# A change to a kernel

A Trainium2 kernel in raw Bass. Each change is traced through the code before it is run; then its result is given, and at the end why.

## The inputs

From the reference program:

~~~python
kernel_name = 'mk_seq_preln_d2_jaxref_r8_6e454f'
~~~

The reference program's inputs, by name, type and shape:

~~~text
L0_attn_x: float32 [8, 512, 128]
L0_attn_Wq: float32 [128, 128]
L0_attn_bq: float32 [128]
L0_attn_Wk: float32 [128, 128]
L0_attn_bk: float32 [128]
L0_attn_Wv: float32 [128, 128]
L0_attn_bv: float32 [128]
L0_attn_Wo: float32 [128, 128]
L0_attn_bo: float32 [128]
L0_attn_W1: float32 [128, 512]
L0_attn_b1: float32 [512]
L0_attn_W2: float32 [512, 128]
L0_attn_b2: float32 [128]
L0_attn_g1: float32 [128]
L0_attn_beta1: float32 [128]
L0_attn_g2: float32 [128]
L0_attn_beta2: float32 [128]
L0_ffn_Wr: float32 [128, 16]
L0_ffn_br: float32 [16]
L0_ffn_W1: float32 [16, 128, 512]
L0_ffn_b1: float32 [16, 512]
L0_ffn_W2: float32 [16, 512, 128]
L0_ffn_b2: float32 [16, 128]
L1_attn_w_qkv: float32 [384, 128]
L1_attn_b_qkv: float32 [384]
L1_attn_w1_write: float32 [64, 128]
L1_attn_w2_write: float32 [64, 128]
L1_attn_w1_read: float32 [64, 128]
L1_attn_w2_read: float32 [64, 128]
L1_attn_w_out: float32 [128, 128]
L1_attn_b_out: float32 [128]
L1_attn_decay_logits: float32 [16]
L1_attn_bias_scale: float32 [16]
L1_ffn_router_w: float32 [8, 128]
L1_ffn_w1: float32 [8, 512, 128]
L1_ffn_b1: float32 [8, 512]
L1_ffn_w2: float32 [8, 128, 512]
L1_ffn_b2: float32 [8, 128]
~~~

## The kernel

This version passes the check below. Parts that the changes do not touch are left out, as marked.

~~~python
from contextlib import ExitStack
import numpy as np
import concourse.bass as bass
from concourse import mybir
F32 = mybir.dt.float32
BF16 = mybir.dt.bfloat16
I32 = mybir.dt.int32
ALU = mybir.AluOpType
ACT = mybir.ActivationFunctionType
AX_X = mybir.AxisListType.X
P = 128
D = 128
B, S = 8, 512
T = S // P
H = 16
HD = D // H
QUAD = 4
# ... lines 18 to 21 left out
PARTS = 3
PAIRS = PARTS * PARTS
STACK = PAIRS * HD
KR0 = 96
def sem(signal):
    return signal[0]
def per_turn(signal):
    return signal[1]
def turn(signal, i, n):
    return signal[0], i * signal[1] + (n + signal[2])
def over(ap, axis, n):
    shape = list(ap.shape)
# ... lines 34 to 46 left out
def build(nc, ins, out, phases="ABCD"):
    ctx = ExitStack()
    with ctx:
        def sb(name, shape, dt=F32):
            return ctx.enter_context(nc.sbuf_tensor(name, shape, dt))
        def dram(name, shape, dt):
            return nc.dram_tensor(name, shape, dt).ap()
        X = sb("X", [P, B * T, D])
        ident = sb("ident", [P, P])
# ... lines 56 to 58 left out
        XN = sb("XN", [P, T, D])
        YN = sb("YN", [P, T, D])
        YT = sb("YT", [P, S])
# ... lines 62 to 86 left out
def load_inputs(nc, ins, c):
    loaded, made = c["loaded"], c["made"]
    with nc.Block() as block:
# ... lines 90 to 94 left out
        def _(pool):
# ... lines 96 to 99 left out
            pool.affine_select(out=c["ident"][:, :], in_=c["ident"][:, :], compare_op=ALU.not_equal, fill=1.0,
                               base=0, pattern=[[-1, P]], channel_multiplier=1)
def spread(rows):
    return rows[:, :].unsqueeze(1).to_broadcast([rows.shape[0], H, S])
# ... lines 104 to 127 left out
def stack_left(sp, stack, row, width, parts_d, signal, head=0):
# ... lines 129 to 136 left out
def stack_right(sp, stack, row, width, parts_d, signal, head=0):
# ... lines 138 to 140 left out
def layer0_attention(nc, ins, c):
    with ExitStack() as ctx:
        def sb(name, shape, dt=F32):
            return ctx.enter_context(nc.sbuf_tensor(name, shape, dt))
        signals, flags = [], []
        def sig(name, per=1, start=1):
            signals.append((ctx.enter_context(nc.semaphore(f"a_{name}")), per, start))
            return signals[-1]
# ... lines 149 to 151 left out
        X, XN, YN, YT, ident = c["X"], c["XN"], c["YN"], c["YT"], c["ident"]
# ... lines 153 to 163 left out
        QS = sb("a_QS", [P, H, S], BF16)
        KS = sb("a_KS", [P, H, S], BF16)
        zero = sb("a_zero", [2, S], BF16)
        one = sb("a_one", [2, S], BF16)
        V = sb("a_V", [P, T, H, 32])
        M = sb("a_M", [P, T, H])
        mh = sb("a_mh", [QUAD, 2, S], BF16)
        ml = sb("a_ml", [QUAD, 2, S], BF16)
# ... lines 172 to 186 left out
        ST = [ctx.enter_context(nc.psum_tensor(f"a_ST{n}", [P, 2, S], F32)) for n in range(2)]
        PV = ctx.enter_context(nc.psum_tensor("a_PV", [P, S], F32))
        TB = ctx.enter_context(nc.psum_tensor("a_TB", [P, S], F32))
        NQ = H // QUAD
        UQ = 2 * QUAD
        UNITS = NQ * UQ
        weights, const, vmade = flag("weights"), flag("const"), flag("vmade")
# ... lines 194 to 206 left out
        mturned, mhigh, mlow = sig("mturned", NQ), sig("mhigh", NQ), sig("mlow", NQ)
        mstacked = sig("mstacked", 32 * NQ, 33)
        scored, exped = sig("scored", UNITS), sig("exped", UNITS, 2)
# ... lines 210 to 264 left out
        def _(sp):
# ... lines 266 to 290 left out
            def stack(i, n):
                first = 2 * QUAD * n
                hs, s = slice(first, first + 2 * QUAD), sem(stacked[n])
# ... lines 294 to 298 left out
            def stack_max(i, g):
                for n, (m, part_made) in enumerate(((mh, mhigh), (ml, mlow))):
                    sp.wait_ge(*turn(part_made, i, g + 1))
                    sp.dma_start(QS[STACK + n:STACK + n + 1, QUAD * g:QUAD * g + QUAD, :], m[:, g % 2, :]
                                 ).then_inc(sem(mstacked), 16)
# ... lines 304 to 319 left out
            sp.wait_ge(*turn(mstacked, B, 0 - 32))
        @block.gpsimd
        def _(pool):
            prime(pool, signals)
            pool.memset(zero[:, :], 0.0).then_inc(const, 1)
            pool.memset(one[:, :], 1.0).then_inc(const, 1)
            pool.wait_ge(weights, block_weights)
# ... lines 327 to 364 left out
        def _(act):
            act.wait_ge(weights, block_weights)
# ... lines 367 to 371 left out
            def split(i, z, n):
                if n == 0:
                    act.wait_ge(*turn(summed, i, z + 1))
                    act.wait_ge(*turn((q_stored, k_stored)[z], i, 0))
                    act.activation(part[:, z, 0, :], rot[:, z, 0, :], ACT.Copy).then_inc(sem(cast), 1)
                else:
                    act.wait_ge(*turn(rest, i, 2 * z + 1))
                    act.activation(part[:, z, 1, :], rot[:, z, 1, :], ACT.Copy).then_inc(sem(cast), 1)
            def minus_max(i, g):
                act.wait_ge(*turn(mturned, i, g + 1))
                act.wait_ge(*turn(mstacked, i, 32 * (g - 1)))
                act.activation(mh[:, g % 2, :], TB[0:QUAD, :], ACT.Copy, scale=-1.0).then_inc(sem(mhigh), 1)
            def tail_at(i, tab):
                act.wait_ge(*turn(at_turned, i, 1))
                act.activation(ATT[:, :], bank(tab, ("at", -1, 0))[:, :], ACT.Copy).then_inc(sem(attT), 1)
# ... lines 387 to 412 left out
            def run(i, tail, prep, tab):
                for u in range(UNITS):
                    act.wait_ge(*turn(scored, i, u + 1))
                    act.wait_ge(*turn(pv, i, u // QUAD - 1))
                    act.activation(PT[:, u % 8, :, :], ST[u % 2][:, :, :], ACT.Exp).then_inc(sem(exped), 1)
# ... lines 418 to 427 left out
        def _(dve):
            dve.memset(QS[64:96, :, :], 0.0).then_inc(const, 1)
            dve.memset(KS[64:96, :, :], 0.0).then_inc(const, 1)
            dve.memset(V[:, :, :, :], 0.0).then_inc(vmade, 1)
            dve.wait_ge(vmade, 1)
            dve.memset(V[:, :, :, HD:HD + 1], 1.0).then_inc(vmade, 1)
            dve.wait_ge(weights, block_weights)
# ... lines 435 to 437 left out
            def rotate(i, n, tab):
                dve.wait_ge(*turn(projected, i, n + 1))
                dve.wait_ge(*turn(rest, i, 0))
                dve.scalar_tensor_tensor(rot[:, n // 2, n % 2, :], bank(tab, ("projected", 1, n))[:, :], cols[:, n:n + 1],
                                         rope[:, n, :], ALU.add, ALU.mult).then_inc(sem(roped), 1)
# ... lines 443 to 495 left out
            def minus_max(i, g):
                dve.wait_ge(*turn(mhigh, i, g + 1))
                dve.scalar_tensor_tensor(ml[:, g % 2, :], TB[0:QUAD, :], -1.0, mh[:, g % 2, :], ALU.mult,
                                         ALU.subtract).then_inc(sem(mlow), 1)
# ... lines 500 to 505 left out
            def run(i, tail, prep, tab):
                for u in range(UNITS):
# ... lines 508 to 528 left out
                    dve.reciprocal(rec[:, :, :], heads[:, :, :, HD]).then_inc(sem(inv), 1)
                    dve.wait_ge(*turn(inv, i, g + 1))
                    dve.wait_ge(*turn(at_turned, i, 0))
                    dve.tensor_tensor(AT[:, :, 32 * g:32 * g + 32].rearrange("p t (j e) -> p t j e", e=HD),
                                      heads[:, :, :, 0:HD], widen(rec[:, :, :], HD), ALU.mult).then_inc(sem(attn), 1)
# ... lines 534 to 538 left out
            dve.wait_ge(*turn(added, B, 0))
        @block.tensor
        def _(pe):
            pe.wait_ge(weights, block_weights)
# ... lines 543 to 607 left out
            def logits(i, tab, batch, n):
                h, t = n // T, n % T
                if n % (2 * QUAD * T) == 0:
                    pe.wait_ge(*turn(stacked[h // QUAD // 2], i + batch, 16 * (PARTS + 2)))
# ... lines 612 to 633 left out
            def turn_values(i, g, more):
                pe.wait_ge(*turn(pvcopied, i, g + 1))
                pe.wait_ge(*turn(attn, i, g))
                pe.wait_ge(*turn(mlow, i, g + 2 if more else NQ))
# ... lines 638 to 640 left out
            def scores(i, u):
                w, j = u // QUAD, u % QUAD
                h = QUAD * (w // 2) + j
                if u % UQ == 0:
                    pe.wait_ge(*turn(mstacked, i, 32 * (w // 2 + 1)))
# ... lines 646 to 650 left out
                last.then_inc(sem(scored), 1)
# ... lines 652 to 657 left out
            def run(i, tail, prep, tab):
                for u in range(UNITS):
# ... lines 660 to 668 left out
                    if u % UQ in (QUAD, QUAD + 1):
                        values(i, 2 * g, (u % UQ - QUAD,))
                    if u % UQ == UQ - 1:
                        more = prep or g < NQ - 1
                        if more:
# ... lines 674 to 677 left out
                        turn_values(i, g, more)
# ... lines 679 to 681 left out
            for use in CLOSING:
                tail_step(use, B, closing)
PAST = 6
# ... lines 685 to 693 stand in the diff
            return ctx.enter_context(nc.sbuf_tensor(f"c_{name}", shape, dt))
        signals, flags = [], []
        def sig(name, per=1, start=1):
            signals.append((ctx.enter_context(nc.semaphore(f"c_{name}")), per, start))
            return signals[-1]
# ... lines 699 to 701 left out
        X, XN, ident = c["X"], c["XN"], c["ident"]
# ... lines 703 to 712 left out
        ramp = sb("ramp", [P, P + 4])
        table_of_decays = sb("table", [P, H, P])
        expo = sb("expo", [P, 4, H])
# ... lines 716 to 724 stand in the diff
        power = sb("power", [P, 2, T * H])
        three_halves = sb("three_halves", [P, 2, T * H])
        halved = sb("halved", [P, 2, T * H], I32)
        qk = sb("qk", [P, 2, S])
        rem = sb("rem", [P, 2, S])
        QS = sb("QS", [P, H, QC], BF16)
        KS = sb("KS", [P, H, S], BF16)
        QI = sb("QI", [PAIRS * PAST, H, S], BF16)
        KI = sb("KI", [PAIRS * PAST, H, S], BF16)
        V = sb("V", [P, T, H, 32])
        inc = sb("inc", [P, S])
# ... lines 736 to 743 stand in the diff
        line = sb("line", [P, 2, T, LINES])
        flat = LP[:, :, :].rearrange("p t n -> p (t n)")
        LQ = flat[:, 0:6 * LINES].rearrange("p (t n) -> p t n", n=LINES)
# ... lines 747 to 751 left out
        q_d = nc.dram_tensor("c_q", [PARTS, P, QC], BF16).ap()
        k_d = nc.dram_tensor("c_k", [PARTS, P, S], BF16).ap()
        r_d = nc.dram_tensor("c_r", [PARTS, LINES, S], BF16).ap()
        w_d = nc.dram_tensor("c_w", [PARTS, LINES, S], BF16).ap()
        rd_d = nc.dram_tensor("c_rd", [PARTS, LINES, QC], BF16).ap()
        wd_d = nc.dram_tensor("c_wd", [PARTS, LINES, S], BF16).ap()
        FB = [ctx.enter_context(nc.psum_tensor(f"c_F{n}", [P, S], F32)) for n in range(4)]
        ST = ctx.enter_context(nc.psum_tensor("c_ST", [P, 2, S], F32))
        PV = ctx.enter_context(nc.psum_tensor("c_PV", [P, S], F32))
        TB = ctx.enter_context(nc.psum_tensor("c_TB", [P, S], F32))
        NQ = H // QUAD
# ... lines 763 to 769 stand in the diff
        norm = norm_signals(sig, 1)
        turned, xT = sig("turned"), sig("xT")
        made_qk, projected = sig("made_qk", 2), sig("projected", 2)
# ... lines 773 to 781 left out
        stored = [sig("stored0", 16 * 6), sig("stored1", 16 * 3)]
        stacked = [sig(f"stacked{n}", 16 * STACKS) for n in range(NQ // 2)]
        passed = sig("passed", NQ // 2 + 4)
# ... lines 785 to 797 stand in the diff
                   "past31": (maxed, lambda n: 4 * n + 2), "past2": (maxed, lambda n: 4 * n + 3),
                   "at": (attT, lambda n: 1), "wo": (added, lambda n: 1)}
        banks = {"turned": 0, "qk": 1, "v": 2, "points": 0, "line": 1, "inc": 0, "diag": 1, "past31": 2, "past2": 3,
                 "at": 2, "wo": 3}
# ... lines 802 to 806 left out
        PLAN = ([(TAIL_AT, ("at", -1, 0)), (WO_AT, ("wo", -1, 0)), (TURNED_AT, ("turned", 1, 0))]
                + [(u, ("qk", 1, n)) for n, u in enumerate(QK_AT)] + [(u, ("points", 1, n)) for n, u in enumerate(POINTS_AT)]
                + [(u, ("line", 1, n)) for n, u in enumerate(LINE_AT)])
        EXTRA = {u: [use for at, use in PLAN if at == u] for u in range(UNITS)}
# ... lines 811 to 845 left out
        def turns(eng, run):
# ... lines 847 to 849 left out
            run(B - 1, True, False, last_turn)
# ... lines 851 to 856 left out
        def _(sp):
            sp.dma_start(WQ[:, :], ins["c_qkv"]).then_inc(weights, 16)
            sp.dma_start(WO[:, :], ins["c_wo"]).then_inc(weights, 16)
            sp.dma_start(WR[:, :], ins["c_read"]).then_inc(weights, 16)
            sp.dma_start(WW[:, 0, :], ins["c_write1"]).then_inc(weights, 16)
            sp.dma_start(WW[:, 1, :], ins["c_write2"]).then_inc(weights, 16)
            sp.dma_start(cols[:, :], ins["c_cols"]).then_inc(weights, 16)
            sp.dma_start(dec[:, 0, :], ins["c_decay"].partition_broadcast(P)).then_inc(weights, 16)
# ... lines 865 to 874 stand in the diff
                sp.sem_inc(sem(passed), 1)
            def store_qk(i):
                for n in range(NQ // 2):
                    sp.wait_ge(*turn(stacked[n], i, 0))
                    hold()
                for z, parts_d in enumerate((q_d, k_d)):
                    sp.wait_ge(*turn(rest, i, 2 * z + 2))
                    for at, q0, q1 in SPANS[0:1 if z else 3]:
                        sp.dma_start(parts_d[:, :, at:at + q1 - q0].rearrange("a p s -> p a s"), part[:, z, :, q0:q1]
# ... lines 884 to 887 left out
            def store_lines(i):
                for n, (dst, at, width) in enumerate(PIECES):
                    sp.wait_ge(*turn(lthird, i, n + 1))
                    sp.dma_start(dst[:, :, at:at + width].rearrange("a p s -> p a s"),
                                 part[0:LINES, n % 2, :, 0:width]).then_inc(sem(stored[n % 2]), 16)
                for z in range(2):
                    sp.wait_ge(*turn(stored[z], i, per_turn(stored[z])))
                    hold()
# ... lines 896 to 903 stand in the diff
                at, s = 2 * QUAD * n, sem(stacked[n])
                hs = slice(at, at + 2 * QUAD)
                stack_left(sp, QI[:, hs, :], 0, PAST, r_d, s, at)
# ... lines 907 to 917 stand in the diff
            for n in range(NQ // 2):
                stack_qk(0, n)
# ... lines 920 to 944 stand in the diff
            pool.memset(identb[:, :], 0.0).then_inc(made, 1)
            pool.memset(mask[:, :], 0.0).then_inc(made, 1)
            pool.iota(ramp[:, 0:P], pattern=[[-1, P]], base=0, channel_multiplier=1,
                      allow_small_or_imprecise_dtypes=True).then_inc(made, 1)
            pool.iota(ramp[:, P:P + 3], pattern=[[P, 3]], base=0, channel_multiplier=1,
# ... lines 950 to 962 stand in the diff
            pool.wait_ge(weights, 16 * NW)
            def prep(i):
                norm_root(pool, c, norm, i, 0)
                for z in range(2):
                    pool.wait_ge(*turn(cast, i, 2 * z + 1))
                    pool.wait_ge(*turn(lcast, i, 0))
                    pool.tensor_tensor(rem[:, z, :], qk[:, z, :], part[:, z, 0, :], ALU.subtract).then_inc(sem(rest), 1)
                    pool.wait_ge(*turn(cast, i, 2 * z + 2))
                    pool.tensor_tensor(part[:, z, 2, :], rem[:, z, :], part[:, z, 1, :], ALU.subtract
                                       ).then_inc(sem(rest), 1)
                for z in range(2):
# ... lines 974 to 977 left out
                    for n, (a, b) in enumerate((ab, cd)):
                        pool.tensor_tensor(prod[:, n, :, :], LP[:, :, a * LINES:(a + 1) * LINES],
                                           LP[:, :, b * LINES:(b + 1) * LINES], ALU.mult).then_inc(sem(product), 1)
# ... lines 981 to 994 left out
                for n, (_, _, width) in enumerate(PIECES):
                    pool.wait_ge(*turn(lcast, i, 2 * n + 2))
                    pool.tensor_tensor(part[0:LINES, n % 2, 2, 0:width], rem[0:LINES, n % 2, 0:width],
                                       part[0:LINES, n % 2, 1, 0:width], ALU.subtract).then_inc(sem(lthird), 1)
# ... lines 999 to 1001 left out
        def _(act):
            act.wait_ge(weights, 16 * NW)
            act.wait_ge(table_made, 1)
            act.activation(dec[:, 2, :], dec[:, 1, :], ACT.Exp, scale=-1.0).then_inc(table_made, 1)
# ... lines 1006 to 1008 left out
            for h in range(H):
                act.activation(table_of_decays[:, h, :], ramp[:, 0:P], ACT.Exp, scale=dec[:, 3, h:h + 1]).then_inc(table_made, 1)
            act.activation(DQ[:, :, :], expo[:, :, :], ACT.Exp).then_inc(table_made, 1)
            def prep_step(u, i, tab):
                if u == TURNED_AT:
                    act.wait_ge(*turn(turned, i, 1))
                    act.wait_ge(*turn(valued, i, 0))
                    act.activation(XT[:, 1:S + 1], bank(tab, ("turned", 1, 0))[:, :], ACT.Copy).then_inc(sem(xT), 1)
                if u in CASTS:
# ... lines 1018 to 1020 left out
                    act.activation(part[:, z, 0, :], qk[:, z, :], ACT.Copy).then_inc(sem(cast), 1)
                    act.wait_ge(*turn(rest, i, 2 * z + 1))
                    act.activation(part[:, z, 1, :], rem[:, z, :], ACT.Copy).then_inc(sem(cast), 1)
                for kind, batch, n in EXTRA.get(u, []):
                    if kind == "points":
                        act.wait_ge(*turn(pointed, i, n + 1))
                        act.wait_ge(*turn(lined, i, 0) if n < T else turn(product, i, 2))
                        act.activation(LP[:, n % T, :], bank(tab, ("points", 1, n))[:, 0:4 * LINES], ACT.Copy
                                       ).then_inc(sem(points), 1)
                for n, (_, _, width) in enumerate(PIECES):
                    if u == LINE_AT[n]:
# ... lines 1032 to 1034 left out
                        act.activation(part[0:LINES, n % 2, 0, 0:width], bank(tab, ("line", 1, n))[0:LINES, 0:width],
                                       ACT.Copy).then_inc(sem(lcast), 1)
                        act.wait_ge(*turn(lrest, i, n + 1))
                        act.activation(part[0:LINES, n % 2, 1, 0:width], rem[0:LINES, n % 2, 0:width], ACT.Copy
                                       ).then_inc(sem(lcast), 1)
            def tail_step(u, i, tab):
                if u == TAIL_AT:
                    act.wait_ge(*turn(at_turned, i, 1))
# ... lines 1043 to 1052 stand in the diff
            def run(i, tail, prep, tab):
                for u in range(UNITS):
                    g = u // UQ
                    act.wait_ge(*turn(scored, i, u + 1))
                    act.wait_ge(*turn(pv, i, g))
                    act.activation(PT[:, u % UQ, :, :], ST[:, :, :], ACT.Exp).then_inc(sem(exped), 1)
# ... lines 1059 to 1062 left out
                    if u % UQ == QUAD and (prep or g < NQ - 1):
                        minus_max(i + (g + 1) // NQ, (g + 1) % NQ)
            turns(act, run)
            tail_step(TAIL_AT, B - 1, closing)
        @block.vector
        def _(dve):
# ... lines 1069 to 1079 stand in the diff
            dve.tensor_scalar(dec[:, 3, :], dec[:, 2, :], -1.0, None, ALU.mult).then_inc(table_made, 1)
            dve.tensor_scalar(ramp[:, 0:P], ramp[:, 0:P], 0.0, None, ALU.max).then_inc(table_made, 1)
            dve.wait_ge(table_made, 5)
# ... lines 1083 to 1089 stand in the diff
                if u == 0:
                    norm_measure(dve, c, norm, i, 0, x_tile)
                if u == TURNED_AT:
                    dve.wait_ge(*turn(turned, i, 0))
                    norm_scale(dve, c, norm, i, 0, lambda t: XN[:, t, :], x_tile)
                for z in range(2):
                    if u == QK_AT[z]:
                        dve.wait_ge(*turn(made_qk, i, z + 1))
                        dve.wait_ge(*turn(rest, i, 0))
                        dve.tensor_scalar(qk[:, z, :], bank(tab, ("qk", 1, z))[:, :], cols[:, z:z + 1],
                                          1.0 if z else float(HD) ** -0.5, ALU.add, ALU.mult).then_inc(sem(projected), 1)
# ... lines 1101 to 1108 left out
                if u == SUMS[1]:
# ... lines 1110 to 1112 left out
                    dve.tensor_scalar(length[:, :, :], length[:, :, :], -0.5, None, ALU.mult).then_inc(sem(root), 1)
                    dve.wait_ge(*turn(root, i, 1))
                    dve.tensor_scalar(guess[:, :, :].bitcast(I32), halved[:, :, :], -1.0, float(0x5f3759df),
                                      ALU.mult, ALU.add).then_inc(sem(root), 1)
                if u == DECAY_AT:
                    dve.wait_ge(*turn(newton, i, 4 * NEWTON))
                    rn = guess[:, :, :].rearrange("p z (t h) -> p z t h", t=T)
                    dve.tensor_tensor(rn[:, 0], rn[:, 0], over(bias[:, :], 1, T), ALU.mult).then_inc(sem(root), 1)
                    dve.wait_ge(*turn(root, i, 4))
                    for z in range(2):
                        v = line[:, z, :, :].rearrange("p t (e h) -> p t e h", e=PAST)
                        dve.tensor_tensor(v, v, over(rn[:, z], 2, PAST), ALU.mult).then_inc(sem(unit), 1)
# ... lines 1125 to 1127 left out
                    for kt in range(T - 1):
                        n = T - 1 - kt
                        dve.tensor_tensor(LQ[:, first:first + n, :].rearrange("p t (e h) -> p t e h", e=PAST),
                                          v[:, kt + 1:T], over(DQ[:, 0:n, :], 2, PAST), ALU.mult).then_inc(sem(decayed), 1)
                        first += n
                    dve.tensor_tensor(LK[:, :, :].rearrange("p t (e h) -> p t e h", e=PAST),
                                      line[:, 1, :, :].rearrange("p t (e h) -> p t e h", e=PAST),
                                      over(over(DQ[:, 3, :], 1, PAST), 1, T), ALU.mult).then_inc(sem(decayed), 1)
                for n, (_, _, width) in enumerate(PIECES):
                    if u == LINE_AT[n]:
                        dve.wait_ge(*turn(lcast, i, 2 * n + 1))
                        dve.wait_ge(*turn(lthird, i, n - 1) if n >= 2 else turn(rest, i, 2 * n + 2))
                        dve.tensor_tensor(rem[0:LINES, n % 2, 0:width], bank(tab, ("line", 1, n))[0:LINES, 0:width],
                                          part[0:LINES, n % 2, 0, 0:width], ALU.subtract).then_inc(sem(lrest), 1)
# ... lines 1142 to 1159 left out
            def maxima(i, h, tab, batch):
# ... lines 1161 to 1163 left out
                dve.tensor_tensor(inc[:, :].rearrange("p (t k) -> p t k", k=P),
                                  bank(tab, ("inc", batch, h))[:, :].rearrange("p (t k) -> p t k", k=P),
                                  over(table_h(h), 1, T), ALU.mult).then_inc(sem(inc_decayed), 1)
# ... lines 1167 to 1174 left out
                dve.wait_ge(*turn(scored, i, UQ * (g - 1)))
                sd = SD[:, g % 2, h % QUAD, :, :]
# ... lines 1177 to 1180 left out
            def table_h(h):
                return table_of_decays[:, h, :]
            def join(i, g):
# ... lines 1184 to 1194 stand in the diff
                maxima(0, h, opening, 1)
            join(0, 0)
            values(0, opening)
            def run(i, tail, prep, tab):
                for u in range(UNITS):
                    g = u // UQ
# ... lines 1201 to 1207 left out
                    if u % UQ < QUAD:
# ... lines 1209 to 1215 left out
                    heads = TB[:, :].rearrange("p (t j e) -> p t j e", t=T, e=32)
                    dve.reciprocal(rec[:, :, :], heads[:, :, :, HD]).then_inc(sem(inv), 1)
                    dve.wait_ge(*turn(inv, i, g + 1))
                    dve.wait_ge(*turn(at_turned, i, 0))
                    dve.tensor_tensor(AT[:, :, 32 * g:32 * g + 32].rearrange("p t (j e) -> p t j e", e=HD),
                                      heads[:, :, :, 0:HD], widen(rec[:, :, :], HD), ALU.mult).then_inc(sem(attn), 1)
# ... lines 1222 to 1224 left out
            for u in (0, WO_AT):
                tail_step(u, B - 1, closing)
            dve.wait_ge(*turn(added, B, 0))
# ... lines 1228 to 1235 stand in the diff
                    pe.wait_ge(*turn(readers[kind][0], i + batch, readers[kind][1](n)))
                return bank(tab, use)
            def prep_step(use, i, tab):
                kind, _, n = use
                b = i + 1
                if kind == "turned":
                    norm_wait(pe, norm, b, 0)
                    f = front(tab, use, i)
                    for t in range(T):
                        last = pe.transpose(f[:, t * P:(t + 1) * P], XN[:, t, :], ident[:, :])
# ... lines 1246 to 1292 left out
            def logits(i, tab, batch, h):
                if h % (2 * QUAD) == 0:
                    pe.wait_ge(*turn(stacked[h // QUAD // 2], i + batch, 16 * STACKS))
# ... lines 1296 to 1307 left out
                for kt in range(3):
                    at = [3 * P, S + P, S + 2 * P][kt]
                    pe.matmul(f[:, kt * P:(kt + 1) * P], QS[0:KR1, h, at:at + P], KS[0:KR1, h, kt * P:(kt + 1) * P],
                              start=True, stop=True)
                pe.matmul(f[:, 3 * P:4 * P], QS[0:KR1, h, P:2 * P], KS[0:KR1, h, 0:P], start=True, stop=True
                          ).then_inc(sem(logit), 1)
                f = front(tab, ("past2", batch, h), i)
                pe.matmul(f[:, 0:P], QS[0:KR1, h, 2 * P:3 * P], KS[0:KR1, h, 0:P], start=True, stop=True)
                pe.matmul(f[:, P:2 * P], QS[0:KR1, h, S:S + P], KS[0:KR1, h, P:2 * P], start=True, stop=True
                          ).then_inc(sem(logit), 1)
            def turn_max(i, g):
                pe.wait_ge(*turn(mjoined, i, g + 1))
                pe.wait_ge(*turn(attn, i, g - 1))
                for t in range(T):
# ... lines 1322 to 1350 stand in the diff
                if g == 0:
                    pe.wait_ge(*turn(vdone, i, 2))
                pe.wait_ge(*turn(pvcopied, i, g))
                def buf(j):
                    return PT[:, j, :, :]
                for kt in range(T):
                    for j in range(QUAD):
# ... lines 1358 to 1364 left out
                            src = buf(j)[:, 1, 3 * P:4 * P]
                        last = pe.matmul(PV[32 * j:32 * j + 32, kt * P:S], V[:, kt, QUAD * g + j, :], src,
                                         start=(kt == 0), stop=(kt == T - 1), skip_group_check=True)
# ... lines 1368 to 1374 stand in the diff
                last.then_inc(sem(pvturned), 1)
            for use in OPENING:
                if use[0] in ("turned", "qk", "points", "line"):
# ... lines 1378 to 1382 left out
            def run(i, tail, prep, tab):
                for u in range(UNITS):
                    g, j = u // UQ, u % UQ
# ... lines 1386 to 1393 left out
                    if j == QUAD:
                        more = prep or g < NQ - 1
# ... lines 1396 to 1404 left out
def experts(nc, ins, c, tag, E):
    first = tag == "L0"
    func = ACT.Relu if first else ACT.Gelu
    with ExitStack() as ctx:
        def sb(name, shape, dt=F32):
            return ctx.enter_context(nc.sbuf_tensor(f"{tag}_{name}", shape, dt))
        signals, flags = [], []
        def sig(name, per=1, start=1):
            signals.append((ctx.enter_context(nc.semaphore(f"{tag}_{name}")), per, start))
            return signals[-1]
# ... lines 1415 to 1417 left out
        NG = B * T
        TOK = NG * P
        CH = 2
# ... lines 1421 to 1423 left out
        HALF = 2
# ... lines 1425 to 1427 left out
        X, XN, ident = c["X"], [c["XN"], c["YN"]], c["ident"]
# ... lines 1429 to 1459 left out
        base = sb("base", [P, 2, CH, NG])
# ... lines 1461 to 1483 left out
        loads, wr_loaded, made = flag("loads"), flag("wr_loaded"), flag("made")
# ... lines 1485 to 1540 left out
        def _(pool):
            prime(pool, signals)
            exact = dict(allow_small_or_imprecise_dtypes=True)
            pool.iota(desc[:, :, :], pattern=[[0, NG], [-1, E]], base=E, channel_multiplier=0, **exact).then_inc(made, 1)
            pool.iota(steps[:, :, :], pattern=[[0, E], [P, NG]], base=0, channel_multiplier=0, **exact).then_inc(made, 1)
            pool.iota(base[:, 0, :, :], pattern=[[NG, CH], [1, NG]], base=-CH * NG, channel_multiplier=0, **exact
                      ).then_inc(made, 1)
            pool.iota(base[:, 1, :, :], pattern=[[0, CH], [0, NG]], base=0, channel_multiplier=1, **exact
                      ).then_inc(made, 1)
            pool.iota(numbers[:, :], pattern=[[1, P]], base=0, channel_multiplier=0, **exact).then_inc(made, 1)
            pool.iota(spare[:, :], pattern=[[P, NT]], base=CH * TOK, channel_multiplier=1, **exact).then_inc(made, 1)
            pool.memset(ones[:, :], 1.0).then_inc(made, 1)
            pool.memset(tri[:, :], 1.0).then_inc(made, 1)
            pool.memset(zeros[:, :], 0.0).then_inc(made, 1)
            pool.memset(consts[:, 0, :], EPS).then_inc(made, 1)
            pool.memset(consts[:, 1, :], -0.5).then_inc(made, 1)
            pool.wait_ge(made, 11)
            pool.affine_select(out=tri[:, :], in_=tri[:, :], compare_op=ALU.is_gt, fill=0.0,
                               base=0, pattern=[[1, P]], channel_multiplier=-1).then_inc(made, 1)
            pool.wait_ge(*turn(kept, B, 0))
# ... lines 1561 to 1586 left out
        def _(act):
            def copy_tokens(i, h):
                act.wait_ge(*turn(turned, i, h + 1))
                act.wait_ge(*turn(logits, i, h + 1 - HALF))
                act.activation(XT[h][:, :], PS[h][:, :], ACT.Copy).then_inc(sem(copied), 1)
# ... lines 1592 to 1617 left out
        def _(dve):
# ... lines 1619 to 1629 left out
            dve.wait_ge(*turn(kept, B, 0))
            dve.wait_ge(rooted, 2)
            with dve.Fori(0, PAIRS_OF_BATCHES) as i:
                for h in range(HALF):
                    dve.wait_ge(*turn(xn_stored[h], i, 0))
                    dve.wait_ge(*turn(turned, i, h + 1 - HALF))
                    for t in range(T):
                        n = (i * HALF + h) * T + t
                        dve.tensor_scalar(XN[h][:, t, :], X[:, bass.ds(n, 1), :].rearrange("p a d -> p (a d)"),
                                          mva[:, bass.ds(n, 1), 0], root[:, 1, bass.ds(n, 1)],
                                          ALU.subtract, ALU.mult).then_inc(sem(out), 1)
            dve.wait_ge(*turn(collected, PAIRS_OF_BATCHES, 0))
            dve.wait_ge(loads, LOADS)
            dve.wait_ge(made, 12)
# ... lines 1644 to 1710 left out
            with dve.Fori(0, PAIRS_OF_BATCHES) as i:
                for h in range(HALF):
                    at = (i * HALF + h) * T
                    dve.wait_ge(*turn(told, i, h + 1 - HALF))
                    for k in range(CH):
                        dve.tensor_tensor(is_row[:, h, k, :, :], over(numbers[:, :], 1, T),
                                          widen(row[:, k, bass.ds(at, T)], P), ALU.is_equal).then_inc(sem(coded), 1)
                        for t in range(T):
                            for z in range(2):
                                dve.tensor_scalar(is_tile[:, h, k, t, z * NT:(z + 1) * NT], numbers[:, 0:NT],
                                                  tile_of[:, k, bass.ds(at + t, 1)], code[:, z, k, bass.ds(at + t, 1)],
                                                  ALU.is_equal, ALU.mult).then_inc(sem(coded), 1)
# ... lines 1723 to 1738 left out
            def set_weights(i, u, e):
                dve.wait_ge(*turn(acted, i, FC * (u - 1)))
                dve.tensor_scalar(W1s[:, u % 2, :], W1[:, bass.ds(e, 1), :].rearrange("p a f -> p (a f)"), 1.0, None,
                                  ALU.mult).then_inc(sem(w1_set), 1)
# ... lines 1743 to 1870 left out
def rotary():
# ... lines 1872 to 1876 left out
    scale = f(1.0) / np.sqrt(f(HD))
    turned = np.arange(D).reshape(H, HD).T.reshape(-1)
    return np.ascontiguousarray(np.stack([cos * scale, sin * scale, cos, sin])[:, turned].astype(f))
def lay_out(v):
# ... lines 1881 to 1905 left out
    pick = lambda w, rows: np.asarray(w)[(heads + np.array(rows)[:, None]).reshape(-1), :].T
# ... lines 1907 to 1933 left out
~~~

## The check

Each version is built for the chip and then run in the instruction-level simulator with its race detector on. The run must end, and the outputs must be finite and agree with the reference within bounds. A version can fail by a data race, a semaphore race, a deadlock, NaN or inf, wrong values, a read of memory that it has not written, or a refusal by the build. The simulator fills memory that was never written with NaN and refuses most reads of bytes that still belong to an earlier tile.

## Change 1, to the kernel above

~~~diff
--- before.py
+++ after.py
@@ -685,9 +685,9 @@
 LINES = H * PAST
 QC = S + S // 2 + P
 IR = STACK
-KR1 = 128
-MR = KR1 - 2
+KR1 = IR + PAIRS * PAST
 NEG = -1.0e30
+LOW = 32
 def layer1_attention(nc, ins, c):
     with ExitStack() as ctx:
         def sb(name, shape, dt=F32):
@@ -716,9 +716,7 @@
         DQ = sb("DQ", [P, 4, H])
         mask = sb("mask", [P, P], BF16)
         identb = sb("identb", [P, P], BF16)
-        only = sb("only", [P, P], BF16)
-        zero = sb("zero", [2, QC], BF16)
-        one = sb("one", [2, S], BF16)
+        pick = sb("pick", [P, QUAD, P], BF16)
         part = sb("part", [P, 2, PARTS, S], BF16)
         length = sb("length", [P, 2, T * H])
         guess = sb("guess", [P, 2, T * H])
@@ -736,8 +734,7 @@
         SD = sb("SD", [P, 2, QUAD, T, P])
         MD = sb("MD", [P, T, H])
         M = sb("M", [P, T, H])
-        mh = sb("mh", [QUAD, 2, QC], BF16)
-        ml = sb("ml", [QUAD, 2, QC], BF16)
+        less = sb("less", [P, 2, S], BF16)
         PT = sb("PT", [P, QUAD + 1, 2, S])
         LP = sb("LP", [P, T, 4 * LINES])
         prod = sb("prod", [P, 2, T, LINES])
@@ -763,7 +760,7 @@
         NEWTON = 3
         UQ = QUAD + 1
         UNITS = UQ * NQ
-        STACKS = 1 + 3 * PARTS + 3
+        STACKS = 3 * PARTS + 3
         SPANS = [(0, 0, S), (S, 2 * P, S), (S + 2 * P, 3 * P, S)]
         weights, made, table_made = flag("weights"), flag("made"), flag("table_made")
         made2 = flag("made2")
@@ -785,13 +782,12 @@
         logit, maxed = sig("logit", 4 * H), sig("maxed", 4 * H)
         inc_decayed, diag = sig("inc_decayed", H), sig("diag", H)
         mjoined, mturned = sig("mjoined", NQ), sig("mturned", NQ)
-        mhigh, mlow = sig("mhigh", 3 * NQ), sig("mlow", 3 * NQ)
-        mstacked = sig("mstacked", 16 * 2 * NQ, 16 * 2 + 1)
+        mhigh, mlow = sig("mhigh", NQ), sig("mlow", NQ)
         scored, exped = sig("scored", UQ * NQ, UQ + 1), sig("exped", UQ * NQ)
         pv, pvcopied, pvturned, inv = sig("pv", NQ), sig("pvcopied", NQ), sig("pvturned", NQ), sig("inv", NQ)
         attn = sig("attn", NQ, 2)
         at_turned, attT, wo, biased, added = sig("at_turned"), sig("attT"), sig("wo"), sig("biased"), sig("added")
-        NW = 10 + 1 + 1 + 1
+        NW = 10 + 1
         readers = {"turned": (xT, lambda n: 1), "qk": (projected, lambda n: n + 1), "v": (vdone, lambda n: n + 1),
                    "points": (points, lambda n: n + 1), "line": (lrest, lambda n: n + 1),
                    "inc": (inc_decayed, lambda n: n + 1), "diag": (diag, lambda n: n + 1),
@@ -865,10 +861,7 @@
             sp.dma_start(bias[:, :], ins["c_bias"].partition_broadcast(P)).then_inc(weights, 16)
             sp.dma_start(bv[:, :], ins["c_bv"].partition_broadcast(P)).then_inc(weights, 16)
             sp.dma_start(bo[:, :], ins["c_bo"].partition_broadcast(P)).then_inc(weights, 16)
-            sp.wait_ge(made, 7)
-            sp.dma_start(KS[MR:KR1, :, :], spread(one)).then_inc(weights, 16)
-            sp.wait_ge(made2, 6)
-            sp.dma_start(only[MR:KR1, :], one[:, 0:P]).then_inc(weights, 16)
+            sp.wait_ge(made2, 5)
             sp.dma_start(rd_d[:, :, 0:P].rearrange("a p s -> p a s"), QS[0:LINES, 0:PARTS, 0:P]).then_inc(weights, 16)
             sp.wait_ge(weights, 16 * NW)
             def hold():
@@ -896,8 +889,7 @@
             def stack_qk(i, n):
                 at, s = 2 * QUAD * n, sem(stacked[n])
                 hs = slice(at, at + 2 * QUAD)
-                sp.wait_ge(*turn(scored, i - 1, 2 * UQ * (n + 1)) if not isinstance(i, int) or i > 0 else (made, 7))
-                sp.dma_start(QS[MR:KR1, hs, :], zero[:, :].unsqueeze(1).to_broadcast([2, 2 * QUAD, QC])).then_inc(s, 16)
+                sp.wait_ge(*turn(scored, i - 1, 2 * UQ * (n + 1)) if not isinstance(i, int) or i > 0 else (made2, 5))
                 stack_left(sp, QS[:, hs, :], 0, HD, q_d, s, at)
                 stack_right(sp, KS[:, hs, :], 0, HD, k_d, s, at)
             def stack_lines(n):
@@ -907,11 +899,6 @@
                 stack_right(sp, KI[:, hs, :], 0, PAST, w_d, s, at)
                 stack_right(sp, KS[:, hs, :], IR, PAST, wd_d, s, at)
                 stack_left(sp, QS[:, hs, :], IR, PAST, rd_d, s, at)
-            def stack_max(i, g):
-                for n, (m, part_made) in enumerate(((mh, mhigh), (ml, mlow))):
-                    sp.wait_ge(*turn(part_made, i, 3 * g + 3))
-                    sp.dma_start(QS[MR + n:MR + n + 1, QUAD * g:QUAD * g + QUAD, :], m[:, g % 2, :]
-                                 ).then_inc(sem(mstacked), 16)
             store_qk(0)
             stored_wait(0, 0)
             stored_wait(0, 1)
@@ -920,25 +907,19 @@
             store_lines(0)
             for n in range(NQ // 2):
                 stack_lines(n)
-            stack_max(0, 0)
             def run(i, tail, prep, tab):
-                stack_max(i, 1)
                 if prep:
                     store_qk(i + 1)
-                stack_max(i, 2)
                 if prep:
                     stored_wait(i + 1, 0)
                     stored_wait(i + 1, 1)
                     stack_qk(i + 1, 0)
                     store_lines(i + 1)
                     stack_lines(0)
-                stack_max(i, 3)
                 if prep:
-                    stack_max(i + 1, 0)
                     stack_qk(i + 1, 1)
                     stack_lines(1)
             turns(sp, run)
-            sp.wait_ge(*turn(mstacked, B, -16 * 2))
         @block.gpsimd
         def _(pool):
             prime(pool, signals)
@@ -950,13 +931,18 @@
                       allow_small_or_imprecise_dtypes=True).then_inc(made, 1)
             pool.iota(ramp[:, P + 3:P + 4], pattern=[[1, 1]], base=P, channel_multiplier=-1,
                       allow_small_or_imprecise_dtypes=True).then_inc(made, 1)
-            pool.memset(zero[:, :], 0.0).then_inc(made, 1)
-            pool.memset(one[:, :], 1.0).then_inc(made, 1)
+            pool.memset(pick[:, :, :], 0.0).then_inc(made, 1)
+            pool.memset(less[:, :, :], 0.0).then_inc(made, 1)
             pool.wait_ge(made, 7)
+            pool.affine_select(out=pick[:, :, :], in_=pick[:, :, :], compare_op=ALU.not_equal, fill=1.0,
+                               base=0, pattern=[[-1, QUAD], [0, P]], channel_multiplier=1).then_inc(made, 1)
             pool.affine_select(out=identb[:, :], in_=identb[:, :], compare_op=ALU.not_equal, fill=1.0,
                                base=0, pattern=[[-1, P]], channel_multiplier=1).then_inc(made, 1)
             pool.affine_select(out=mask[:, :], in_=mask[:, :], compare_op=ALU.is_ge, fill=NEG,
                                base=0, pattern=[[-1, P]], channel_multiplier=1).then_inc(made, 1)
+            pool.wait_ge(made, 10)
+            pool.affine_select(out=pick[:, :, :], in_=pick[:, :, :], compare_op=ALU.not_equal, fill=1.0,
+                               base=-LOW, pattern=[[-1, QUAD], [0, P]], channel_multiplier=1).then_inc(made, 1)
             pool.wait_ge(table_made, 6 + H)
             pool.affine_select(out=table_of_decays[:, :, :], in_=table_of_decays[:, :, :], compare_op=ALU.is_gt, fill=0.0,
                                base=0, pattern=[[0, H], [-1, P]], channel_multiplier=1).then_inc(made, 1)
@@ -1043,10 +1029,8 @@
                     act.activation(ATT[:, :], bank(tab, ("at", -1, 0))[:, :], ACT.Copy).then_inc(sem(attT), 1)
             def minus_max(i, g):
                 act.wait_ge(*turn(mturned, i, g + 1))
-                act.wait_ge(*turn(mstacked, i, 32 * (g - 1)))
-                for at, q0, q1 in SPANS:
-                    act.activation(mh[:, g % 2, at:at + q1 - q0], TB[0:QUAD, q0:q1], ACT.Copy, scale=-1.0
-                                   ).then_inc(sem(mhigh), 1)
+                act.wait_ge(*turn(scored, i, UQ * (g - 1)))
+                act.activation(less[0:QUAD, g % 2, :], TB[0:QUAD, :], ACT.Copy, scale=-1.0).then_inc(sem(mhigh), 1)
             for u in range(UNITS):
                 prep_step(u, 0, opening)
             minus_max(0, 0)
@@ -1069,11 +1053,10 @@
             dve.memset(V[:, :, :, :], 0.0).then_inc(made2, 1)
             dve.memset(QS[:, :, 0:P], 0.0).then_inc(made2, 1)
             dve.memset(XT[:, 0:1], 0.0).then_inc(made2, 1)
-            dve.memset(only[:, :], 0.0).then_inc(made2, 1)
             dve.memset(three_halves[:, :, :], 1.5).then_inc(made2, 1)
+            dve.wait_ge(made2, 4)
+            dve.memset(V[:, :, :, HD:HD + 1], 1.0).then_inc(made2, 1)
             dve.wait_ge(made2, 5)
-            dve.memset(V[:, :, :, HD:HD + 1], 1.0).then_inc(made2, 1)
-            dve.wait_ge(made2, 6)
             dve.wait_ge(weights, 16 * NW)
             dve.tensor_scalar(dec[:, 1, :], dec[:, 0, :], -44.0, None, ALU.max).then_inc(table_made, 1)
             dve.wait_ge(table_made, 3)
@@ -1083,7 +1066,7 @@
             dve.tensor_tensor(expo[:, :, :], dec[:, 3, :].unsqueeze(1).to_broadcast([P, 4, H]),
                               widen(ramp[:, P:P + 4], H), ALU.mult).then_inc(table_made, 1)
             dve.wait_ge(table_made, 7 + H)
-            dve.wait_ge(made, 10)
+            dve.wait_ge(made, 12)
             def prep_step(u, i, tab):
                 def x_tile(t):
                     return X[:, bass.ds(i * T + t, 1), :].rearrange("p a d -> p (a d)")
@@ -1184,11 +1167,9 @@
                 hs = slice(QUAD * g, QUAD * g + QUAD)
                 dve.wait_ge(*turn(maxed, i, 4 * QUAD * (g + 1)))
                 dve.tensor_tensor(MD[:, 1:T, hs], MD[:, 1:T, hs], M[:, 1:T, hs], ALU.max).then_inc(sem(mjoined), 1)
-                dve.wait_ge(*turn(mhigh, i, 3 * g + 3))
-                for at, q0, q1 in SPANS:
-                    dve.scalar_tensor_tensor(ml[:, g % 2, at:at + q1 - q0], TB[0:QUAD, q0:q1], -1.0,
-                                             mh[:, g % 2, at:at + q1 - q0], ALU.mult, ALU.subtract
-                                             ).then_inc(sem(mlow), 1)
+                dve.wait_ge(*turn(mhigh, i, g + 1))
+                dve.scalar_tensor_tensor(less[LOW:LOW + QUAD, g % 2, :], TB[0:QUAD, :], -1.0, less[0:QUAD, g % 2, :],
+                                         ALU.mult, ALU.subtract).then_inc(sem(mlow), 1)
             for u in range(UNITS):
                 prep_step(u, 0, opening)
             for h in range(QUAD):
@@ -1228,8 +1209,8 @@
         @block.tensor
         def _(pe):
             pe.wait_ge(weights, 16 * NW)
-            pe.wait_ge(made, 10)
-            pe.wait_ge(made2, 6)
+            pe.wait_ge(made, 12)
+            pe.wait_ge(made2, 5)
             def front(tab, use, i):
                 if tab[use][1]:
                     kind, batch, n = tab[use][1]
@@ -1322,29 +1303,35 @@
                     last = pe.transpose(TB[0:QUAD, t * P:(t + 1) * P], MD[:, t, QUAD * g:QUAD * g + QUAD],
                                         ident[:, :])
                 last.then_inc(sem(mturned), 1)
-            def diagonal(out, g, j, t):
-                pe.matmul(out, only[:, :], QS[0:KR1, QUAD * g + j, t * P:(t + 1) * P], start=True, stop=False)
-                return pe.matmul(out, SD[:, g % 2, j, t, :], ident[:, :], start=False, stop=True)
+            def diagonal(out, g, j, t, last=False):
+                return pe.matmul(out, SD[:, g % 2, j, t, :], ident[:, :], start=False, stop=last)
+            def lessen(out, g, j, q0):
+                pe.matmul(out, pick[:, j, :], less[:, g % 2, q0:q0 + out.shape[1]], start=True, stop=False)
             def scores(i, g, j):
                 h = QUAD * g + j
                 if j == 0:
-                    pe.wait_ge(*turn(mstacked, i, 32 * (g + 1)))
+                    pe.wait_ge(*turn(mhigh, i, g + 1))
+                    pe.wait_ge(*turn(mlow, i, g + 1))
                 u = UQ * g + j
                 pe.wait_ge(*turn(exped, i, u))
                 if j < QUAD:
+                    lessen(ST[:, 0, :], g, j, 0)
                     diagonal(ST[:, 0, 0:P], g, j, 0)
-                    pe.matmul(ST[:, 0, P:S], KS[0:KR1, h, 0:P], QS[0:KR1, h, P:S], start=True, stop=True)
+                    pe.matmul(ST[:, 0, P:S], KS[0:KR1, h, 0:P], QS[0:KR1, h, P:S], start=False, stop=True)
+                    lessen(ST[:, 1, 0:3 * P], g, j, P)
                     diagonal(ST[:, 1, 0:P], g, j, 1)
                     pe.matmul(ST[:, 1, P:3 * P], KS[0:KR1, h, P:2 * P], QS[0:KR1, h, S:S + 2 * P],
-                              start=True, stop=True)
-                    diagonal(ST[:, 1, 3 * P:4 * P], g, j, 3).then_inc(sem(scored), 1)
+                              start=False, stop=True)
+                    lessen(ST[:, 1, 3 * P:4 * P], g, j, 3 * P)
+                    diagonal(ST[:, 1, 3 * P:4 * P], g, j, 3, True).then_inc(sem(scored), 1)
                 else:
                     for k in range(QUAD):
                         h = QUAD * g + k
                         at = (k % 2) * 2 * P
+                        lessen(ST[:, k // 2, at:at + 2 * P], g, k, 2 * P)
                         diagonal(ST[:, k // 2, at:at + P], g, k, 2)
                         last = pe.matmul(ST[:, k // 2, at + P:at + 2 * P], KS[0:KR1, h, 2 * P:3 * P],
-                                         QS[0:KR1, h, S + 2 * P:QC], start=True, stop=True)
+                                         QS[0:KR1, h, S + 2 * P:QC], start=False, stop=True)
                     last.then_inc(sem(scored), 1)
             def values(i, g):
                 pe.wait_ge(*turn(exped, i, UQ * (g + 1)))
@@ -1368,7 +1355,7 @@
                 last.then_inc(sem(pv), 1)
             def turn_values(i, g, more):
                 pe.wait_ge(*turn(pvcopied, i, g + 1))
-                pe.wait_ge(*turn(mlow, i, 3 * (g + 2 if more else NQ)))
+                pe.wait_ge(*turn(mlow, i, g + 2 if more else NQ))
                 pe.wait_ge(*turn(attn, i, g))
                 for t in range(T):
                     last = pe.transpose(TB[:, t * P:(t + 1) * P], pvs[:, t * P:(t + 1) * P], ident[:, :])
~~~

### Trace

1. Hunks, in order.
 - Constants: KR1 becomes IR + PAIRS*PAST; MR goes; LOW = 32 arrives.
 - SBUF: `only`, `zero`, `one`, `mh`, `ml` go; `pick` and `less` arrive.
 - STACKS loses 1; mhigh and mlow drop to NQ per turn; mstacked goes; NW goes from 13 to 11.
 - SP: `wait_ge(made, 7)` and two constant DMAs go; the made2 wait drops to 5; the zero DMA and stack_max go.
 - Pool: two memsets replaced; two affine_selects on `pick` added; `made` ends at 12.
 - ACT and DVE: the max parts go to `less`; made2 is recounted; DVE waits `made` 12.
 - PE: `lessen` added, start/stop flags changed, waits changed.

2. Sizes. HD = 8, PAIRS = 9, STACK = IR = 72, so KR1 = 72 + 54 = 126. Rows 0..71 come from stack_qk and 72..125 from stack_lines, so the contraction reads no removed row. Per partition, `pick` (1024 B) and `less` (2048 B) replace `only` 256, `zero` 1792, `one` 1024, and `mh` and `ml` 3584 each. Space shrinks.

3. Stack counts. The old 13 was one zero DMA, three lefts of PARTS and three rights. Without the zero DMA it is 9 + 3 = 12, which is the new STACKS. The bodies of stack_left and stack_right are left out, but the old constant fits this split.

4. made2 counts. V, QS, XT and three_halves give 4; `dve.wait_ge(made2, 4)`; the ones in V give 5. SP and PE wait for 5. Closed. NW: WQ, WO, WR, two WW, cols, dec, bias, bv, bo and the rd_d store are 11. Closed.

5. `made` counts. Pool does identb, mask, three iotas, pick and less: 7. Three affine_selects give 10. `pool.wait_ge(made, 10)` precedes the second in-place select on pick, which gives 11, and table_of_decays gives 12. The first select sets pick[j, j, :] where p - j = 0, the second pick[32 + j, j, :]. Both survive.

6. Operand legality. ACT writes less[0:4], starting at partition 0. DVE reads TB[0:4] in PSUM and less[0:4] in SBUF, and writes less[32:36]. Only one tensor input is in PSUM, there is only one SBUF input, and the output starts on a quadrant. The output is SBUF, so bf16 raises no PSUM write rule. Closed.

7. Values of `lessen`. pick[:, j, :].T @ less gives less[j, q] + less[32 + j, q] on every key partition; other rows are zero from the memset. ST[:, 0, :] takes q 0..511. ST[:, 1, 0:384] takes q 128..511, matching diagonal 1 and QS[S:S+2P]. ST[:, 1, 384:512] takes q 384..511, matching diagonal 3. The fifth unit takes q 256..511 per head, matching diagonal 2 and span 3. All agree.

8. Does a second `start=True` in one bank destroy a sum? The Trainium skill's PSUM page says the start clears bits of the whole 2 KiB bank but no data. In ST[:, 1] the first 384 columns already have both their adds before the second start, and the next adds hit only 384..511, whose bits that start's matmul has set. In the fifth unit, k = 1 starts after k = 0 is complete. PE matmuls run in program order. Each bank's last matmul has stop=True. Sound.

9. Reuse of `less`. Group g writes slot g % 2, last read by group g - 2. ACT waits `turn(scored, i, UQ * (g - 1))`: for g = 2, five units, so group 0 is finished; for g = 3, ten. For g = 0 of batch i it is 20i - 5 past the prime, so group 2 of the earlier batch is finished. minus_max(g + 1) runs after ACT has waited for unit 5g + 4, so the wait is already met and cannot cycle. DVE writes after mhigh, and PE waits mhigh and mlow g + 1. turn_values waits mlow g + 2, which is the old count divided by 3. Closed.

10. The removed waits. `sp.wait_ge(made, 7)` stood before two DMAs that counted into `weights`. In the old form, reaching weights 16 * 13 therefore implied that Pool's first seven instructions were complete. Does any engine rely on that implication? DVE does `dve.wait_ge(made2, 5)`, `dve.wait_ge(weights, 16 * NW)`, writes dec[:, 1], waits table_made 3, writes dec[:, 3], then
 `dve.tensor_scalar(ramp[:, 0:P], ramp[:, 0:P], 0.0, None, ALU.max)`.
 Those bytes come from Pool's `pool.iota(ramp[:, 0:P], ...).then_inc(made, 1)`. DVE's own `dve.wait_ge(made, 12)` stands after the ramp max, after the expo product and after table_made 7 + H.

11. Search for another ordering. Weights 1..10 are plain loads on SP with no wait; the eleventh follows `sp.wait_ge(made2, 5)`, a DVE semaphore. So weights 16 * 11 holds with no Pool increment at all. table_made 1 is DVE's dec[:, 1]; 2 is ACT's Exp after weights. The third lies in lines 1006 to 1008, which are left out; only a `made` wait there before that increment could order it, and no printed line suggests one. Pool's own table_made wait is 6 + H, later. Prime's semaphores are not waited on by DVE before this point.

12. The same gap covers `expo`, where DVE reads ramp[:, P:P + 4], written by the other two iotas. ACT's table_of_decays loop reads ramp[:, 0:P] behind DVE, so it inherits the gap. `less`, by contrast, is safe: ACT's first write waits mturned from PE, and PE waits made 12.

13. Does timing hide it? Pool's iotas likely finish well before the loads land, so the value would probably be right and no NaN would appear. A race detector judges by semaphores, and here a Pool write and a DVE read-modify-write of ramp have no chain between them.

14. Weighing. The new data path through pick, less and ST is consistent in counts, slots and values. The fault is the ordering lost with the SP wait: Pool's iota into `ramp` against DVE's max and expo. It is met in the setup of layer 1, before any loop, on every schedule. The forecast is a data race on `ramp`; the one reservation is the three unseen ACT lines.

Verdict before the run: it fails with a data race (chance of passing: 12 in 100).

### Result

The version failed with a data race.

~~~text
RaceCondition: Single-core race (core 0)
READ(c_ramp) without proper synchronization with prior op WRITE(c_ramp) which is Pool instruction #301, but this READ is only synchronized with Pool instructions through #298.
Prior Instruction I-6721 :  PL Iota out=[dt.float32@c_ramp_set:[[132, 128], [1, 128]]] pattern=[[-1, 128]] base=0 channel_multiplier=1  update:S[c_made]++1
Current Instruction I-7467 : DVE TensorScalarPtr out=[dt.float32@c_ramp_set:[[132, 128], [1, 128]]] in=[dt.float32@c_ramp_set:[[132, 128], [1, 128]], 0] op0=AluOpType.max reverse0=False op1=AluOpType.bypass reverse1=False apply_transpose=False is_tensor_scalar_addr=False is_scalar_tensor_tensor=False is_tensor_tensor_scan=False negate_second_output=False  update:S[c_table_made]++1
~~~

## Trying a fix

Steps 10 and 11 found it: Pool #301 is the first iota into `ramp`, while DVE's `ALU.max` (I-7467) is synchronized only through #298. The repair must order Pool's iotas into `ramp` before DVE reads their bytes, in that read and in the `expo` product of step 12.

~~~diff
--- before.py
+++ after.py
@@ -1062,4 +1062,5 @@
             dve.wait_ge(table_made, 3)
             dve.tensor_scalar(dec[:, 3, :], dec[:, 2, :], -1.0, None, ALU.mult).then_inc(table_made, 1)
+            dve.wait_ge(made, 7)
             dve.tensor_scalar(ramp[:, 0:P], ramp[:, 0:P], 0.0, None, ALU.max).then_inc(table_made, 1)
             dve.wait_ge(table_made, 5)
~~~

The count 7 covers all three iotas. Pool's later `made` increments follow its own wait for 7, so they cannot race with this wait, and Pool reaches 7 before it needs `table_made`: no cycle. ACT's read of `ramp` follows DVE's max, likely through a left-out wait. No count or space changes. What remains is a second fault hidden behind the setup, chiefly in the shared accumulation groups of `ST`, whose sums step 8 found sound. Chance of passing: 86 in 100.

The patched version passed the check.

The pass confirms that the wait closes the reported race and that the new data path agrees with the reference; the patched version was not run on a chip. The patch cures the fault and keeps the whole change. It gives up the overlap of DVE's max with the seven Pool instructions that the wait counts, four memsets among them. The same wait covers `expo`. The forecast's ACT link rests on left-out lines.

## Why change 1 failed

The rule that decides the case is in the Trainium skill's overview: engines run independently and synchronize only through semaphores, and unsynced access to the same memory is a real hazard. On hardware the ramp could therefore come out wrong if the iotas came late (not run). Before the change, DVE's `dve.wait_ge(weights, 16 * NW)` with NW = 13 protected these reads, since three of the counted DMAs, the two that the change deletes and the `rd_d` store, stood behind `sp.wait_ge(made, 7)`.

The trace in hindsight. The forecast was right. Steps 10 and 11 decided it and hold: one asked which engine had leaned on the removed wait through `weights`, the other showed that 16 * 11 is reached without Pool. Step 11 rested partly on left-out ACT lines; the message settles that nothing there ordered DVE with the iota. Step 3 rested on the unseen stack bodies, and the patched version passing with STACKS = 12 supports it. Step 13's timing, that the iotas "likely finish well before the loads land", is a guess and was not run. The gap on `expo` in step 12 follows from the code, but no run showed it alone, since the message stops at the ramp max.

To carry over. When a change deletes DMAs together with the wait in front of them, list every engine that waits on the semaphore those DMAs incremented, and check which writes by other engines that count had also been proving complete.
